# Image blocks with four-direction selective scans, convolution branch and FP8 feed-forward

A Trainium2 kernel in Tile, and a series of changes to it. Each change is traced through the code, then its result is given.

The kernel sends 16 images through two layers. `first`, `middle` and `final` are generators that issue projections, convolutions, norms and feed-forward as background work, while `scans` walks 32 phases of 288 steps. A step makes a decay on ScalarE into PSUM and an input product on GpSimd, runs the scan on VectorE, and multiplies by C on VectorE or GpSimd as a running load estimate decides. TensorE folds pairs of steps into one `py` accumulator per 16-step group, in the only `psy` slot, and `stored` copies it out and writes `s["y"]` over the sync queue. Each phase's background work is paced by `WORK` between steps 4 and 275, and a phase's scan reads what the previous phase's work put in DRAM. The code order inside `tc.manual_schedule()`, together with tile dependencies and slot counts, orders the engines.

## The inputs

The reference program's inputs, by name, type and shape:

~~~text
x: float32 [16, 48, 48, 96]
L0_conv_in_proj_w: float32 [384, 96]
L0_conv_conv_w: float32 [3, 3, 1, 192]
L0_conv_conv_b: float32 [192]
L0_conv_x_proj_w: float32 [4, 38, 192]
L0_conv_dt_proj_w: float32 [4, 192, 6]
L0_conv_dt_proj_b: float32 [4, 192]
L0_conv_A_log: float32 [4, 192, 16]
L0_conv_Ds: float32 [4, 192]
L0_conv_out_proj_w: float32 [96, 192]
L0_conv_e1_w: float32 [384, 192]
L0_conv_e1_b: float32 [384]
L0_conv_bn1_g: float32 [384]
L0_conv_bn1_b: float32 [384]
L0_conv_bn1_m: float32 [384]
L0_conv_bn1_v: float32 [384]
L0_conv_e2_w: float32 [3, 3, 1, 384]
L0_conv_e2_b: float32 [384]
L0_conv_bn2_g: float32 [384]
L0_conv_bn2_b: float32 [384]
L0_conv_bn2_m: float32 [384]
L0_conv_bn2_v: float32 [384]
L0_conv_e3_w: float32 [96, 384]
L0_conv_e3_b: float32 [96]
L0_conv_se1_w: float32 [48, 96]
L0_conv_se1_b: float32 [48]
L0_conv_se2_w: float32 [96, 48]
L0_conv_se2_b: float32 [96]
L0_ffn_W1: float32 [384, 96]
L0_ffn_b1: float32 [384]
L0_ffn_W2: float32 [96, 384]
L0_ffn_b2: float32 [96]
L1_conv_in_proj_w: float32 [384, 96]
L1_conv_conv_w: float32 [192, 1, 3, 3]
L1_conv_conv_b: float32 [192]
L1_conv_x_proj_w: float32 [4, 38, 192]
L1_conv_dt_proj_w: float32 [4, 192, 6]
L1_conv_dt_proj_b: float32 [4, 192]
L1_conv_A_logs: float32 [768, 16]
L1_conv_Ds: float32 [768]
L1_conv_out_norm_g: float32 [192]
L1_conv_out_norm_b: float32 [192]
L1_conv_out_proj_w: float32 [96, 192]
L1_ffn_W1: float32 [384, 96]
L1_ffn_b1: float32 [384]
L1_ffn_W2: float32 [96, 384]
L1_ffn_b2: float32 [96]
~~~

## The kernel

This version passes the check below.

~~~python
import collections
import inspect
import itertools
from contextlib import ExitStack
import numpy as np
import concourse.bass as bass
import concourse.tile as tile
from concourse import mybir
from concourse._compat import with_exitstack
from concourse.masks import make_identity
F32 = mybir.dt.float32
F16 = mybir.dt.float16
F8 = mybir.dt.float8e5
AF = mybir.ActivationFunctionType
ALU = mybir.AluOpType
AX = mybir.AxisListType
NB = 16
HW = 48
L = HW * HW
DM = 96
DI = 192
NS = 16
DR = 6
NT = L // 128
HID = 384
PW = HW + 2
SUB = 384
CH = 2 * SUB
NCH = L // CH
ND = 32
NG = 4
GROUPS = NS // NG
STEPS = 2 * NCH * 12 * GROUPS
SPARE = 1.0
_P = np.arange(128)
KK = np.stack([np.zeros(128, int), (_P >= 64).astype(int), np.ones(128, int)])
DD = np.stack([_P, 128 + _P % 64, _P])
DB = 128 + _P % 64
class Pack:
    def __init__(self):
        self.at, self.n, self.parts = {}, 0, []
    def add(self, name, a):
        a = np.asarray(a)
        a = a.reshape(a.shape[0], -1)
        self.at[name] = (self.n, a.shape[1], a.shape[0])
        self.n += a.shape[1]
        self.parts.append(a)
    def array(self):
        out = np.zeros((128, self.n), np.float32)
        for (at, width, rows), a in zip(self.at.values(), self.parts):
            out[:rows, at : at + width] = a
        return out
def pack_scan(pk, t, in_proj_w, conv_w, conv_b, x_proj_w, dt_proj_w, dt_proj_b, a_log, ds, out_w):
    wt = in_proj_w.T
    pk.add(t + "wxa", wt[:, :128])
    pk.add(t + "wxb", wt[:, DB])
    pk.add(t + "wza", wt[:, DI : DI + 128])
    pk.add(t + "wzb", wt[:, DI + 128 :])
    pairs = np.zeros((128, 6), np.float32)
    pairs[:64, :3], pairs[64:, :3], pairs[:64, 3:] = conv_w[128:, 0::3], conv_w[128:, 1::3], conv_w[128:, 2::3]
    pk.add(t + "cw", np.concatenate([conv_w[:128], pairs], 1))
    pk.add(t + "cb", np.stack([conv_b[:128], conv_b[DB]], 1))
    wbc = np.zeros((128, 3, 4, NS, 2), np.float32)
    wdt = np.zeros((128, 3, 4, DR), np.float32)
    dtw = np.zeros((4, DR, 2, 3, 128), np.float32)
    vec = np.zeros((128, 2, 3), np.float32)
    dsv = np.zeros((128, 2, 3), np.float32)
    al = np.zeros((ND, NG, 2, 3, 4, GROUPS), np.float32)
    for pair in range(2):
        for j in range(3):
            k = 2 * pair + KK[j]
            rows = x_proj_w[k, :, DD[j]]
            for kk in range(2):
                on = KK[j] == kk
                wdt[on, j, 2 * pair + kk] = rows[on, :DR]
                wbc[on, j, 2 * pair + kk, :, 0] = rows[on, DR : DR + NS]
                wbc[on, j, 2 * pair + kk, :, 1] = rows[on, DR + NS :]
                dtw[2 * pair + kk, :, pair, j, on] = dt_proj_w[k, DD[j]][on]
            vec[:, pair, j] = dt_proj_b[k, DD[j]]
            dsv[:, pair, j] = ds[k, DD[j]]
            rates = a_log[k, DD[j]].reshape(4, ND, GROUPS, NG)
            al[:, :, pair, j] = rates.transpose(1, 3, 0, 2)
    pk.add(t + "wbc", wbc)
    pk.add(t + "wdt", wdt)
    pk.add(t + "dtw", dtw.reshape(4 * DR, -1))
    pk.add(t + "dtb", vec)
    pk.add(t + "ds", dsv)
    pk.add(t + "al", al.reshape(128, -1))
    pk.add(t + "owa", out_w.T[:128])
    pk.add(t + "owb", out_w.T[128:])
def cols(v, n=3):
    return np.asarray(v).reshape(n, 128).T
def folds():
    return np.repeat(np.eye(ND, dtype=np.float32), NG, 0)
def sub(ap):
    return ap.rearrange("p (q f) -> p q f", f=SUB)
def img(ap, w=HW):
    return ap.rearrange("p (h w) -> p h w", w=w)
def swapped(ap):
    return ap.rearrange("p (w h) -> p h w", h=HW)
NQ = L // SUB
PQ = SUB // HW
TQ = SUB // 128
class Net:
    def __init__(self, ctx, tc, wpack, at, b2, ffw):
        self.tc, self.nc = tc, tc.nc
        nc = self.nc
        pool = lambda name, **kw: ctx.enter_context(tc.tile_pool(name=name, **kw))
        self.const = pool("const", bufs=1)
        self.dram = pool("dram", bufs=1, space=bass.MemoryType.DRAM)
        self.small = pool("small", bufs=2)
        self.sw = pool("sw", bufs=2)
        self.ps = pool("ps", bufs=2, space=bass.MemoryType.PSUM)
        self.psy = pool("psy", bufs=1, space=bass.MemoryType.PSUM)
        self.big = pool("big", bufs=6)
        self.one = pool("one", bufs=1)
        self.work = pool("work", bufs=2)
        self.pq = pool("pq", bufs=2, space=bass.MemoryType.PSUM)
        self.w = self.const.tile([128, wpack.shape[1]], F32, name="wpack_sb")
        self.at = at
        half = wpack.shape[1] // 2
        nc.sync.dma_start(self.w[:, :half], wpack[:, :half])
        nc.scalar.dma_start(self.w[:, half:], wpack[:, half:])
        self.ident = self.const.tile([128, 128], F32, name="ident")
        make_identity(nc, self.ident)
        self.ones = self.const.tile([128, 1], F32, name="ones")
        nc.vector.memset(self.ones, 1.0)
        self.centre = self.const.tile([128, 4, DI], F32, name="centre")
        nc.vector.memset(self.centre, -1.0 / DI)
        nc.vector.memset(self.centre[64:, 1, :], 0.0)
        nc.vector.memset(self.centre[:64, 2, :], 0.0)
        for k, n, at in ((0, slice(0, 128), 0), (1, slice(0, 64), 128), (2, slice(64, 128), 128), (3, slice(0, 128), 0)):
            c = self.centre[n, k, at : at + n.stop - n.start]
            nc.vector.tensor_tensor(c, c, self.ident[n, n], ALU.add)
        self.ident16 = self.const.tile([128, 128], F16, name="ident16")
        nc.vector.tensor_copy(self.ident16, self.ident)
        self.ones16 = self.const.tile([128, 128], F16, name="ones16")
        nc.vector.memset(self.ones16, 0.0)
        nc.vector.memset(self.ones16[:1, :], 1.0)
        self.eps = {}
        for e in (1e-6, 1e-5):
            self.eps[e] = self.const.tile([128, 1], F32, name=f"eps{len(self.eps)}")
            nc.vector.memset(self.eps[e], e)
        self.a, self.skip = {}, {}
        for t in ("l0", "l1"):
            a = self.const.tile([128, 2 * 12 * GROUPS], F32, name=t + "_a")
            nc.scalar.activation(a, self.get(t + "al"), AF.Exp)
            nc.vector.tensor_scalar_mul(a, a, -1.0)
            self.a[t] = a
            d = self.small.tile([128, 3], F32, name="dsum")
            dv = self.get(t + "ds")
            nc.vector.tensor_tensor(d, dv[:, 0:3], dv[:, 3:6], ALU.add)
            self.skip[t] = self.const.tile([128, 3, 128], F32, name=t + "_skip")
            for j in range(3):
                nc.vector.tensor_scalar_mul(self.skip[t][:, j, :], self.ident, d[:, j : j + 1])
        self.bn = {}
        for t, bias in (("bn1", "e1b"), ("bn2", "e2b")):
            s = self.const.tile([128, 3], F32, name=t + "_s")
            nc.scalar.activation(s, self.get(t + "v"), AF.Sqrt, bias=self.eps[1e-5])
            nc.vector.reciprocal(s, s)
            nc.vector.tensor_tensor(s, s, self.get(t + "g"), ALU.mult)
            b = self.const.tile([128, 3], F32, name=t + "_b")
            nc.vector.tensor_tensor(b, self.get(bias), self.get(t + "m"), ALU.subtract)
            nc.vector.tensor_tensor(b, b, s, ALU.mult)
            nc.vector.tensor_tensor(b, b, self.get(t + "b"), ALU.add)
            self.bn[t] = (s, b)
        self.ow1 = {}
        for v, name in (("g", "ong"), ("b", "onb")):
            for i, half in enumerate("ab"):
                n = (128, 64)[i]
                o = self.const.tile([n, DM], F32, name=f"ow{half}{v}")
                nc.vector.tensor_scalar_mul(o, self.get("l1ow" + half), self.get(name)[:n, i : i + 1])
                self.ow1[v, half] = o
        self.ff = {}
        for i, t in enumerate(("l0", "l1")):
            st = self.bigt([128, HID + 3 * DM], "st")
            nc.sync.dma_start(st, ffw[:, i])
            w8 = self.const.tile([128, HID + 3 * DM], F8, name=t + "_w8")
            nc.vector.tensor_copy(w8, st, saturate=False)
            b8 = self.small.tile([128, 3], F8, name="b8")
            nc.vector.tensor_copy(b8, self.get(t + "b1"), saturate=False)
            b1 = self.const.tile([128, 3], F32, name=t + "_b1")
            nc.vector.tensor_copy(b1, b8)
            b2s = self.bigt([128, DM], "b2s")
            nc.scalar.dma_start(b2s, b2[i : i + 1, :].broadcast_to([128, DM]))
            b28 = self.bigt([128, DM], "b28", F8)
            nc.vector.tensor_copy(b28, b2s, saturate=False)
            b2q = self.const.tile([128, TQ * DM], F16, name=t + "_b2")
            for k in range(TQ):
                nc.vector.tensor_copy(b2q[:, k * DM : (k + 1) * DM], b28)
            self.ff[t] = (w8, b1, b2q)
        self.taps = {}
        twice = self.bigt([128, 128], "twice")
        for i in range(2):
            nc.vector.tensor_tensor(
                twice[:, 64 * i : 64 * i + 64], self.ident[:, :64], self.ident[:, 64:], ALU.add
            )
        for name, w, at, of, n in (
            ("l0a", "l0cw", 0, self.ident, 9),
            ("l0b", "l0cw", 9, twice, 6),
            ("l1a", "l1cw", 0, self.ident, 9),
            ("l1b", "l1cw", 9, twice, 6),
            ("e0", "e2w", 0, self.ident, 9),
            ("e1", "e2w", 9, self.ident, 9),
            ("e2", "e2w", 18, self.ident, 9),
        ):
            dg = self.one.tile([128, 9, 128], F32, name="dg")
            nc.vector.memset(dg, 0.0)
            for k in range(n):
                nc.vector.tensor_scalar_mul(dg[:, k, :], of, self.get(w)[:, at + k : at + k + 1])
            d = self.dram.tile([128, 9 * 128], F32, name="taps_" + name)
            nc.sync.dma_start(d, dg.rearrange("p k m -> p (k m)"))
            self.taps[name] = d
        self.load = {"gp": 0.0, "ve": 0.0}
        self.s = []
        for i in range(2):
            d = lambda name, shape: self.dram.tile(shape, F32, name=f"{name}_{i}")
            self.s.append(
                {
                    "x": d("x", [128, NT * DM]),
                    "xt": d("xt", [DM, L]),
                    "u": [d(f"u{j}", [128, L]) for j in range(3)],
                    "y": [d(f"y{j}", [128, L]) for j in range(3)],
                    "bc": d("bc", [4 * NS, NCH * 2 * CH]),
                    "dd": {(p, j): d(f"dd{p}{j}", [128, NCH * 2 * CH]) for p in range(2) for j in range(3)},
                }
            )
    def get(self, name):
        at, width, rows = self.at[name]
        return self.w[:rows, at : at + width]
    def bigt(self, shape, name, dt=F32):
        return self.big.tile(shape, dt, name=name, tag="big")
    def pst(self, name="pst"):
        return self.pq.tile([128, 512], F32, name=name, tag="pq")
    def piped(self, n, weight, *stages, by=2):
        vals = [None] * n
        n2 = n // by
        assert n2 * by == n
        for t in range(n2 + len(stages) - 1):
            for k in reversed(range(len(stages))):
                for q in range(by * (t - k), by * (t - k + 1)) if 0 <= t - k < n2 else ():
                    vals[q] = stages[k](q, vals[q])
            yield weight
    def columns(self, weight, put, *terms, by=2):
        nc = self.nc
        def product(q, _):
            o = self.pst()
            for k, (w, y) in enumerate(terms):
                y = y(q) if callable(y) else img(y[:, q * SUB : (q + 1) * SUB])
                nc.tensor.matmul(
                    img(o[: w.shape[1], :SUB]), lhsT=w, rhs=y, start=(k == 0), stop=(k == len(terms) - 1)
                )
            return o
        yield from self.piped(NQ, weight, product, put, by=by)
    def gp(self, us):
        self.load["gp"] += us
    def ve(self, us):
        self.load["ve"] += us
    def norm(self, x, eps):
        nc = self.nc
        m = self.small.tile([128, NT], F32, name="m")
        nc.vector.tensor_reduce(m, x, AX.X, ALU.add)
        nc.vector.tensor_scalar_mul(m, m, -1.0 / DM)
        self.ve(2.4)
        yield 1
        xm = self.bigt([128, NT, DM], "xm")
        for i in range(NT):
            nc.scalar.activation(xm[:, i, :], x[:, i, :], AF.Identity, bias=m[:, i : i + 1])
            if i % 3 == 2:
                yield 0.8
        sq = self.bigt([128, NT, DM], "sq")
        for i in range(2):
            at = slice(i * NT // 2, (i + 1) * NT // 2)
            nc.scalar.activation(sq[:, at], xm[:, at], AF.Square)
            yield 0.8
        s = self.small.tile([128, NT], F32, name="s")
        nc.vector.tensor_reduce(s, sq, AX.X, ALU.add)
        self.ve(2)
        yield 1
        nc.scalar.activation(s, s, AF.Sqrt, bias=self.eps[eps], scale=1.0 / DM)
        yield 1.5
        r = self.small.tile([128, NT], F32, name="r")
        nc.vector.reciprocal(r, s)
        yield 1
        for i in range(NT):
            nc.scalar.activation(xm[:, i, :], xm[:, i, :], AF.Identity, scale=r[:, i : i + 1])
            if i % 3 == 2:
                yield 0.8
        return xm
    def channels_first(self, xn, dt, name):
        nc = self.nc
        xt = self.bigt([DM, L], name, dt)
        def turned(q, _):
            p = self.pst()
            for i in range(TQ):
                nc.tensor.transpose(p[:DM, i * 128 : (i + 1) * 128], xn[:, TQ * q + i, :], self.ident)
            return p
        def put(q, p):
            out = xt[:, q * SUB : (q + 1) * SUB]
            if dt == F32:
                nc.scalar.copy(out, p[:DM, :SUB])
            else:
                nc.scalar.activation(out, p[:DM, :SUB], AF.Identity, saturate=False)
        yield from self.piped(NQ, 0.9, turned, put)
        return xt
    def padded(self, name):
        nc = self.nc
        p = self.bigt([128, PW * PW], name)
        nc.gpsimd.memset(p[:, : PW + 1], 0.0)
        sides = p[:, PW - 2 : PW - 2 + PW * (PW - 1)].rearrange("p (r w) -> p r w", w=PW)
        nc.gpsimd.memset(sides[:, :, 0:3], 0.0)
        nc.gpsimd.memset(p[:, PW * (PW - 1) :], 0.0)
        return p
    def inside(self, p, q, x=1):
        return img(p, PW)[:, 1 + PQ * q : 1 + PQ + PQ * q, x : x + HW]
    def diagonals(self, name):
        dg = self.one.tile([128, 9, 128], F32, name="dg")
        self.nc.scalar.dma_start(dg.rearrange("p k m -> p (k m)"), self.taps[name])
        return dg
    def conv(self, p, dg, put, half=False):
        nc = self.nc
        if half:
            taps = [(k, 0, 128) for k in range(3)] + [(k, 2, 64) for k in range(3)]
        else:
            taps = [(*divmod(k, 3), 128) for k in range(9)]
        last = None
        for q in range(NQ):
            o = self.pst()
            for k, (i, j, n) in enumerate(taps):
                nc.tensor.matmul(
                    img(o[:, :SUB]),
                    lhsT=dg[:n, k, :],
                    rhs=img(p[:n], PW)[:, PQ * q + i : PQ * q + i + PQ, j : j + HW],
                    start=(k == 0),
                    stop=(k == len(taps) - 1),
                )
                if k == 5 and last is not None:
                    put(q - 1, last)
                if k % 3 == 2:
                    yield 1
            last = o
        yield 1
        put(NQ - 1, last)
        yield 0.6
    def before(self, t, s, x):
        nc = self.nc
        xn = yield from self.norm(x, 1e-6)
        xt = yield from self.channels_first(xn, F32, "xt")
        nc.sync.dma_start(s["xt"], xt)
        u = [None] * 3
        cb = self.get(t + "cb")
        for name, half in (("wxa", "a"), ("wxb", "b")):
            dg = self.diagonals(t + half)
            p = self.padded(name)
            def pixels(q, o):
                if half == "a":
                    nc.scalar.copy(self.inside(p, q), img(o[:, :SUB]))
                else:
                    nc.scalar.copy(self.inside(p[:64], q), img(o[:64, :SUB]))
                    nc.scalar.copy(self.inside(p[64:], q, 0), img(o[64:, :SUB]))
            yield from self.columns(0.9 if half == "a" else 1.2, pixels, (self.get(t + name), xt))
            if half == "a":
                u[0] = self.bigt([128, L], "u0")
                def put(q, o):
                    nc.scalar.activation(
                        u[0][:, q * SUB : (q + 1) * SUB], o[:, :SUB], AF.Identity, bias=cb[:, 0:1]
                    )
                yield from self.conv(p, dg, put)
                nc.scalar.activation(u[0], u[0], AF.Silu)
                yield 2
                nc.sync.dma_start(s["u"][0], u[0])
                u[2] = self.bigt([128, L], "u2")
                for i in range(3):
                    at = slice(i * HW // 3, (i + 1) * HW // 3)
                    nc.scalar.copy(swapped(u[2])[:, at], img(u[0])[:, at])
                    yield 1
                nc.sync.dma_start(s["u"][2], u[2])
            else:
                u[1] = self.bigt([128, L], "u1")
                def put(q, o):
                    nc.scalar.activation(
                        u[1][:64, q * SUB : (q + 1) * SUB], o[:64, :SUB], AF.Identity, bias=cb[:64, 1:2]
                    )
                    nc.scalar.activation(
                        swapped(u[1][64:])[:, PQ * q : PQ * q + PQ, :],
                        img(o[64:, :SUB]),
                        AF.Identity,
                        bias=cb[64:, 1:2],
                    )
                yield from self.conv(p, dg, put, True)
                nc.scalar.activation(u[1], u[1], AF.Silu)
                yield 2
                nc.sync.dma_start(s["u"][1], u[1])
        wbc = self.get(t + "wbc").rearrange("p (j m) -> p j m", j=3)
        wdt = self.get(t + "wdt").rearrange("p (j m) -> p j m", j=3)
        dts = self.bigt([4 * DR, L], "dts")
        def put(q, o):
            nc.scalar.copy(dts[:, q * SUB : (q + 1) * SUB], o[: 4 * DR, :SUB])
        yield from self.columns(1, put, *((wdt[:, j, :], u[j]) for j in range(3)), by=1)
        rows = {}
        def put(q, o):
            c, half = divmod(q, 2)
            if half == 0:
                rows[c] = self.work.tile([128, CH], F32, name="row", tag="w3")
            nc.scalar.copy(rows[c][:, half * SUB : (half + 1) * SUB], o[:, :SUB])
            if half == 1:
                to = s["bc"].rearrange("r (c w f) -> r c w f", c=NCH, w=2)[:, c]
                nc.sync.dma_start(to, rows[c])
        yield from self.columns(1, put, *((wbc[:, j, :], u[j]) for j in range(3)), by=1)
        dtw = self.get(t + "dtw").rearrange("p (a m) -> p a m", m=128)
        def inputs(pair, j, dl):
            to = s["dd"][pair, j].rearrange("p (c w f) -> p c w f", c=NCH, w=2)
            for c in range(NCH):
                du = self.work.tile([128, CH], F32, name="du", tag="w3")
                cs = slice(c * CH, (c + 1) * CH)
                nc.gpsimd.tensor_tensor(du, dl[:, cs], u[j][:, cs], ALU.mult)
                self.gp(1.82)
                if c == 0:
                    nc.sync.dma_start(to[:, :, 0, :], dl.rearrange("p (c f) -> p c f", c=NCH))
                nc.sync.dma_start(to[:, c, 1, :], du)
                yield
        beside = iter(())
        for pair in range(2):
            for j in range(3):
                col = 3 * pair + j
                dl = self.bigt([128, L], "dl")
                def put(q, o):
                    nc.scalar.activation(
                        dl[:, q * SUB : (q + 1) * SUB],
                        o[:, :SUB],
                        AF.Identity,
                        bias=self.get(t + "dtb")[:, col : col + 1],
                    )
                for w in self.columns(1, put, (dtw[:, col, :], dts)):
                    next(beside, None)
                    yield w
                nc.scalar.activation(dl, dl, AF.Softplus)
                yield 2
                beside = inputs(pair, j, dl)
        for _ in beside:
            yield 1.3
    def scans(self, phases):
        nc, tc = self.nc, self.tc
        steps = []
        for f, (t, s, _, _) in enumerate(phases):
            for pair in range(2):
                for c in range(NCH) if pair == 0 else reversed(range(NCH)):
                    for j in range(3):
                        for i in range(0, 4, 2):
                            for g in range(GROUPS):
                                steps += [(f, t, s, pair, c, j, i + k, g) for k in range(2)]
        rates = {t: a.rearrange("p (a b i g) -> p a b i g", a=2, b=3, i=4) for t, a in self.a.items()}
        todo = [work for _, _, work, _ in phases]
        total = [w for _, _, _, w in phases]
        given = [0.0] * len(phases)
        ds, bcs, firsts, cur, pys, hcs = {}, {}, {}, {}, {}, {}
        folds, done = collections.deque(), []
        kept = {"carry": None, "before": None, "here": True}
        def ready(f):
            assert f == 0 or todo[f - 1] is None, "what a scan reads is not written yet"
        def load_d(tile):
            f, t, s, pair, c, j, i, g = steps[tile // 2 * 2 * GROUPS + tile % 2]
            ready(f)
            d = self.sw.tile([128, 2, CH], F32, name="d", bufs=4)
            rows = s["dd"][pair, j][32 * i : 32 * i + 32, c * 2 * CH : (c + 1) * 2 * CH]
            nc.sync.dma_start(d.rearrange("p w f -> p (w f)"), rows.unsqueeze(1).broadcast_to([ND, NG, 2 * CH]))
            ds[tile] = d
        def load_bc(block, g):
            f, t, s, pair, c, j, i, _ = steps[block * 6 * GROUPS]
            ready(f)
            b = self.sw.tile([128, 2, CH], F32, name="bc", bufs=6)
            at = (2 * pair + KK[j][32 * i]) * NS + g * NG
            rows = s["bc"][at : at + NG, c * 2 * CH : (c + 1) * 2 * CH]
            nc.sync.dma_start(b.rearrange("p w f -> p (w f)"), rows.unsqueeze(0).broadcast_to([ND, NG, 2 * CH]))
            bcs[block, g] = b
        def load_first(group):
            f, t, s, pair, c, j, i, g = steps[group * 4 * GROUPS]
            ready(f)
            firsts[group] = self.sw.tile([128, CH], F32, name="first", bufs=1)
            nc.sync.dma_start(firsts[group], s["u" if pair == 0 else "y"][j][:, c * CH : (c + 1) * CH])
        def of(n):
            return ds[n // (2 * GROUPS) * 2 + n % 2], bcs[n // (6 * GROUPS), n // 2 % GROUPS]
        def decays(n):
            f, t, s, pair, c, j, i, g = steps[n]
            a = self.ps.tile([128, 2, 512], F32, name="a", tag="ps").rearrange("p q f -> p (q f)")[:, :CH]
            nc.scalar.activation(a, of(n)[0][:, 0, :], AF.Exp, scale=rates[t][:, pair, j, i, g : g + 1])
            cur["a", n] = a
        def added(n):
            d, bc = of(n)
            b = self.sw.tile([128, CH], F32, name="b", bufs=4)
            nc.gpsimd.tensor_tensor(b, d[:, 1, :], bc[:, 0, :], ALU.mult)
            cur["b", n] = b
        def folded(n, hcs):
            f, t, s, pair, c, j, i, g = steps[n]
            group = n // (4 * GROUPS)
            if (i, g) == (0, 0):
                py = self.psy.tile([128, 2, 512], F32, name="py")
                pys[group] = py
                first = firsts.pop(group)
                for q in range(2):
                    nc.tensor.matmul(
                        py[:, q, :SUB],
                        lhsT=self.skip[t][:, j, :] if pair == 0 else self.ident,
                        rhs=first[:, q * SUB : (q + 1) * SUB],
                        start=True,
                        stop=False,
                    )
                if (group + 1) * 4 * GROUPS % STEPS:
                    load_first(group + 1)
            py = pys[group]
            for q in range(2):
                for k in range(2):
                    nc.tensor.matmul(
                        py[32 * (i + k) : 32 * (i + k) + 32, q, :SUB],
                        lhsT=self.fold,
                        rhs=hcs[k][:, q * SUB : (q + 1) * SUB],
                        start=False,
                        stop=(g == GROUPS - 1),
                    )
            if (i, g) == (2, GROUPS - 1):
                done.append(group)
        def stored(group):
            f, t, s, pair, c, j, i, g = steps[group * 4 * GROUPS]
            yt = self.sw.tile([128, CH], F32, name="yt", bufs=1)
            nc.scalar.copy(sub(yt), pys.pop(group)[:, :, :SUB])
            nc.sync.dma_start(s["y"][j][:, c * CH : (c + 1) * CH], yt)
        def step(n):
            f, t, s, pair, c, j, i, g = steps[n]
            if (j, i, g) == (0, 0, 0):
                kept["before"] = kept["carry"] if c != (0, NCH - 1)[pair] else None
                kept["carry"] = self.sw.tile([128, 12 * GROUPS], F32, name="carry")
            way = (lambda ap: ap) if pair == 0 else (lambda ap: ap[:, ::-1])
            last = CH - 1 if pair == 0 else 0
            at = (4 * j + i) * GROUPS + g
            start = 0.0 if kept["before"] is None else kept["before"][:, at : at + 1]
            a, b, cc = cur.pop(("a", n)), cur.pop(("b", n)), of(n)[1][:, 1, :]
            load = self.load
            load["gp"] = max(load["gp"], load["ve"] - 4.0)
            here = load["gp"] + 2 * 1.82 > load["ve"] + 1.81 + SPARE
            load["gp"] += 1.82 if here else 2 * 1.82
            load["ve"] += 2.76 if here else 1.81
            h = a if here else self.sw.tile([128, CH], F32, name="h")
            nc.vector.tensor_tensor_scan(way(h), way(a), way(b), start, ALU.mult, ALU.add)
            hc = self.sw.tile([128, CH], F32, name="hc", bufs=6)
            def product():
                (nc.vector if here else nc.gpsimd).tensor_tensor(hc, h, cc, ALU.mult)
            if here:
                product()
                product = None
            if c != (NCH - 1, 0)[pair]:
                nc.scalar.copy(kept["carry"][:, at : at + 1], h[:, last : last + 1])
            hcs[n] = hc
            if n % 2:
                folds.append((n + (3 if not here else 1 if kept["here"] else 2), n - 1))
            kept["here"] = here
            return product
        blocks, tiles = len(steps) // (6 * GROUPS), len(steps) // GROUPS
        bc_at = collections.defaultdict(list)
        for block in range(blocks):
            for g, slot in enumerate((-16, -16, -6, -4)):
                at = block * 6 * GROUPS
                bc_at[at + (slot if at % STEPS else max(slot, -10))].append((block, g))
        for n in range(-4 * GROUPS - 2, len(steps) + 4):
            for block, g in bc_at.get(n, ()):
                load_bc(block, g)
            if (n + 8) % STEPS == 0 and n + 8 < len(steps):
                load_first((n + 8) // (4 * GROUPS))
            if (n + 2) % (2 * GROUPS) == 0:
                tile = (n + 2) // GROUPS + 2
                for k in range(tile, tile + 2):
                    if 0 <= k < tiles:
                        load_d(k)
            if 0 <= n < len(steps):
                f = n // STEPS
                share = (n % STEPS + 1 - START) / (END - START)
                here = 0
                while todo[f] is not None and (share >= 1 or given[f] < total[f] * share - (here > 0)):
                    w = next(todo[f], None)
                    if w is None:
                        todo[f] = None
                    else:
                        given[f] += w
                        here += w
            if done:
                stored(done.pop())
            product = step(n) if 0 <= n < len(steps) else None
            if 0 <= n + 2 < len(steps):
                decays(n + 2)
            if 0 <= n + 3 < len(steps):
                added(n + 3)
            if product:
                product()
            while folds and folds[0][0] <= n and not (done and folds[0][1] % (4 * GROUPS) == 0):
                _, m = folds.popleft()
                folded(m, (hcs.pop(m), hcs.pop(m + 1)))
    def loaded_y(self, s):
        y = []
        for j in range(3):
            y.append(self.bigt([128, L], f"y{j}"))
            self.nc.scalar.dma_start(y[j], s["y"][j])
        same = lambda yj: lambda q: img(yj[:, q * SUB : (q + 1) * SUB])
        turned = lambda yj: lambda q: swapped(yj)[:, q * PQ : (q + 1) * PQ]
        xt = self.bigt([DM, L], "xt")
        self.nc.scalar.dma_start(xt, s["xt"])
        return xt, y, same(y[0]), same(y[1]), turned(y[1]), turned(y[2])
    def merge(self, s):
        nc = self.nc
        xt, y, y0, y1, y1t, y2t = self.loaded_y(s)
        yield 2
        def put(q, o):
            nc.scalar.copy(y[0][:, q * SUB : (q + 1) * SUB], o[:, :SUB])
        yield from self.columns(0.85, put, (self.ident, y0), (self.ident, y2t), by=1)
        def put(q, o):
            nc.scalar.copy(y[1][:64, q * SUB : (q + 1) * SUB], o[:64, :SUB])
        yield from self.columns(0.85, put, (self.ident[:, :64], y1), (self.ident[:, 64:], y1t), by=1)
        return xt, y[0], y[1][:64]
    def gate(self, t, xt, ya, yb):
        nc = self.nc
        z = []
        for name, n in (("wza", 128), ("wzb", 64)):
            zi = self.bigt([n, L], name)
            z.append(zi)
            def put(q, o):
                nc.scalar.copy(zi[:, q * SUB : (q + 1) * SUB], o[:n, :SUB])
            yield from self.columns(0.9, put, (self.get(t + name), xt))
        for zi in z:
            nc.scalar.activation(zi, zi, AF.Silu)
        yield 3
        for c in range(NCH):
            for zi, y in zip(z, (ya, yb)):
                cs = slice(c * CH, (c + 1) * CH)
                nc.gpsimd.tensor_tensor(y[:, cs], y[:, cs], zi[:, cs], ALU.mult)
                self.gp(1.82)
                yield 0.8
        return z
    def branch(self, ya, yb, src):
        nc = self.nc
        s1, b1 = self.bn["bn1"]
        s2, b2 = self.bn["bn2"]
        t2 = self.bigt([DM, L], "t2")
        for m in range(3):
            dg = self.diagonals(f"e{m}")
            p = self.padded("e1")
            def pixels(q, o):
                nc.scalar.activation(
                    self.inside(p, q), img(o[:, :SUB]), AF.Relu, bias=b1[:, m : m + 1], scale=s1[:, m : m + 1]
                )
            ms = slice(m * 128, (m + 1) * 128)
            yield from self.columns(1.4, pixels, (self.get("e1a")[:, ms], ya), (self.get("e1c")[:, ms], yb))
            full = self.bigt([128, L], "tm")
            def put(q, o):
                nc.scalar.activation(
                    full[:, q * SUB : (q + 1) * SUB],
                    o[:, :SUB],
                    AF.Relu,
                    bias=b2[:, m : m + 1],
                    scale=s2[:, m : m + 1],
                )
            yield from self.conv(p, dg, put)
            def put(q, o):
                cs = slice(q * SUB, (q + 1) * SUB)
                if m == 0:
                    nc.scalar.activation(t2[:, cs], o[:DM, :SUB], AF.Identity, bias=self.get("e3b"))
                else:
                    nc.scalar.copy(t2[:, cs], o[:DM, :SUB])
            terms = [(self.get("e3w")[:, m * DM : (m + 1) * DM], full)]
            if m > 0:
                terms.append((self.ident[:DM, :DM], t2))
            yield from self.columns(0.9 if m == 0 else 1.4, put, *terms)
            if m == 1:
                x = self.tokens(src)
        mean = self.small.tile([DM, 1], F32, name="mean")
        nc.vector.tensor_reduce(mean, t2, AX.X, ALU.add)
        nc.vector.tensor_scalar_mul(mean, mean, 1.0 / L)
        self.ve(2.7)
        yield 1.5
        o = self.pst()
        nc.tensor.matmul(o[:48, :1], lhsT=self.get("se1w"), rhs=mean, start=True, stop=True)
        yield 1
        s48 = self.small.tile([48, 1], F32, name="s48")
        nc.scalar.activation(s48, o[:48, :1], AF.Relu, bias=self.get("se1b"))
        yield 1
        o = self.pst()
        nc.tensor.matmul(o[:DM, :1], lhsT=self.get("se2w"), rhs=s48, start=True, stop=True)
        yield 1
        s96 = self.small.tile([DM, 1], F32, name="s96")
        nc.scalar.activation(s96, o[:DM, :1], AF.Sigmoid, bias=self.get("se2b"))
        yield 1.5
        dg = self.small.tile([DM, DM], F32, name="dg96", bufs=1)
        nc.vector.tensor_scalar_mul(dg, self.ident[:DM, :DM], s96)
        yield 1
        return t2, dg, x
    def products(self, o, q, terms, start):
        for i in range(TQ):
            at = (TQ * q + i) * 128
            for k, (y, w) in enumerate(terms):
                self.nc.tensor.matmul(
                    o[:, i * DM : (i + 1) * DM],
                    lhsT=y[:, at : at + 128],
                    rhs=w,
                    start=start and k == 0,
                    stop=k == len(terms) - 1 and (start or i == TQ - 1),
                )
    def rows(self, x, q):
        return x[:, TQ * q : TQ * (q + 1), :].rearrange("p s c -> p (s c)")
    def add_out(self, x, terms, scaled=(), scale=None):
        nc = self.nc
        def first(q, _):
            o = self.pst()
            self.products(o, q, scaled, True)
            return o
        def times(q, o):
            y = self.work.tile([128, TQ * DM], F32, name="y2", tag="w3")
            for i in range(TQ):
                at, cs = TQ * q + i, slice(i * DM, (i + 1) * DM)
                nc.scalar.activation(y[:, cs], o[:, cs], AF.Identity, scale=scale[:, at : at + 1])
            return y
        def second(q, y):
            o = self.pst()
            for k, yk in enumerate([self.rows(x, q)] + ([] if y is None else [y])):
                nc.tensor.matmul(o[:, : TQ * DM], lhsT=self.ident, rhs=yk, start=k == 0, stop=False)
            self.products(o, q, terms, False)
            return o
        def put(q, o):
            nc.scalar.copy(self.rows(x, q), o[:, : TQ * DM])
        yield from self.piped(NQ, 1.7 if scaled else 1.2, *([first, times] if scaled else []), second, put, by=1)
    def centred(self, s):
        nc = self.nc
        xt, y, *parts = self.loaded_y(s)
        sqa, sqb = (self.bigt([n, L], "sq") for n in (128, 64))
        yield 2
        def put(n, into, sq):
            def put(q, o):
                cs = slice(q * SUB, (q + 1) * SUB)
                nc.scalar.activation(sq[:, cs], o[:n, :SUB], AF.Square)
                nc.scalar.copy(into[:n, cs], o[:n, :SUB])
            return put
        halves = [
            self.columns(1.7, put(n, into, sq), *((self.centre[:, k, at : at + n], p) for k, p in enumerate(parts)), by=1)
            for n, into, sq, at in ((128, y[0], sqa, 0), (64, y[1], sqb, 128))
        ]
        for weights in zip(*halves):
            yield from weights
        ya, yb = y[0], y[1][:64]
        o = self.pst()
        for i in range(NT):
            for k, sq in enumerate((sqa, sqb)):
                nc.tensor.matmul(
                    o[:, i : i + 1],
                    lhsT=sq[:, i * 128 : (i + 1) * 128],
                    rhs=self.ones[: sq.shape[0], :],
                    start=(k == 0),
                    stop=(k == 1),
                )
            if i % 3 == 2:
                yield 0.8
        yield 0.5
        r = self.small.tile([128, NT], F32, name="rt")
        nc.scalar.activation(r, o[:, :NT], AF.Sqrt, bias=self.eps[1e-5], scale=1.0 / DI)
        yield 1.5
        nc.vector.reciprocal(r, r)
        return xt, ya, yb, r
    def feed_forward(self, t, x):
        nc = self.nc
        w8, b1, b2 = self.ff[t]
        xn = yield from self.norm(x, 1e-5)
        xq = yield from self.channels_first(xn, F8, "xq")
        hq = self.bigt([128, 3, L], "hq", F8)
        h1 = {}
        def hidden(n, _):
            q, m = divmod(n, 3)
            o = self.pst()
            nc.tensor.matmul(
                o[:, :SUB],
                lhsT=w8[:DM, m * 128 : (m + 1) * 128],
                rhs=xq[:, q * SUB : (q + 1) * SUB],
                start=True,
                stop=True,
            )
            return o
        def rounded(n, o):
            q, m = divmod(n, 3)
            if m == 0:
                h1[q] = self.work.tile([128, 3, SUB], F16, name="h1", tag="w3")
            nc.scalar.copy(h1[q][:, m, :], o[:, :SUB])
            nc.scalar.activation(h1[q][:, m, :], h1[q][:, m, :], AF.Relu, bias=b1[:, m : m + 1])
        def packed(n, _):
            q, m = divmod(n, 3)
            if m == 2:
                nc.vector.tensor_copy(hq[:, :, q * SUB : (q + 1) * SUB], h1[q], saturate=False)
                self.ve(1)
        yield from self.piped(3 * NQ, 0.8, hidden, rounded, packed, by=1)
        def product(q, _):
            o = self.pst()
            for i in range(TQ):
                at = (TQ * q + i) * 128
                for m in range(3):
                    nc.tensor.matmul(
                        o[:, i * DM : (i + 1) * DM],
                        lhsT=hq[:, m, at : at + 128],
                        rhs=w8[:, HID + m * DM : HID + (m + 1) * DM],
                        start=(m == 0),
                        stop=(m == 2),
                    )
            return o
        y1 = self.bigt([128, NT, DM], "y1", F16)
        def half(q, o):
            nc.scalar.copy(self.rows(y1, q), o[:, : TQ * DM])
        yield from self.piped(NQ, 1, product, half)
        def biased(q, _):
            o = self.pst()
            nc.tensor.matmul(o[:, : TQ * DM], lhsT=self.ident16, rhs=self.rows(y1, q), start=True, stop=False)
            nc.tensor.matmul(o[:, : TQ * DM], lhsT=self.ones16, rhs=b2, start=False, stop=True)
            return o
        yield from self.piped(NQ, 0.9, biased, half)
        def added(q, _):
            o = self.pst()
            nc.tensor.matmul(o[:, : TQ * DM], lhsT=self.ident, rhs=self.rows(x, q), start=True, stop=False)
            nc.tensor.matmul(o[:, : TQ * DM], lhsT=self.ident16, rhs=self.rows(y1, q), start=False, stop=True)
            return o
        def put(q, o):
            nc.scalar.copy(self.rows(x, q), o[:, : TQ * DM])
        yield from self.piped(NQ, 0.9, added, put)
    def tokens(self, src):
        x = self.bigt([128, NT, DM], "xs")
        self.nc.scalar.dma_start(x, src)
        return x
    def first(self, i, src):
        x = self.tokens(src)
        yield 3
        yield from self.before("l0", self.s[i], x)
    def middle(self, i, src):
        nc, s = self.nc, self.s[i]
        xt, ya, yb = yield from self.merge(s)
        yield from self.gate("l0", xt, ya, yb)
        t2, dg, x = yield from self.branch(ya, yb, src)
        yield from self.add_out(x, [(ya, self.get("l0owa")), (yb, self.get("l0owb")), (t2, dg)])
        yield from self.feed_forward("l0", x)
        nc.sync.dma_start(s["x"], x.rearrange("p s c -> p (s c)"))
        yield from self.before("l1", s, x)
    def final(self, i, out):
        nc, s = self.nc, self.s[i]
        xt, ya, yb, r = yield from self.centred(s)
        x = self.tokens(s["x"].rearrange("p (s c) -> p s c", c=DM))
        za, zb = yield from self.gate("l1", xt, ya, yb)
        yield from self.add_out(
            x,
            [(za, self.ow1["b", "a"]), (zb, self.ow1["b", "b"])],
            [(ya, self.ow1["g", "a"]), (yb, self.ow1["g", "b"])],
            r,
        )
        yield from self.feed_forward("l1", x)
        nc.sync.dma_start(out, x)
WORK = {"first": 124.8, "middle": 303.0, "final": 109.4}
START, END = 4, 276
@with_exitstack
def metaformer_kernel(ctx: ExitStack, tc: tile.TileContext, x, wpack, at, b2, ffw, fold, out):
    nc = tc.nc
    net = Net(ctx, tc, wpack, at, b2, ffw)
    net.fold = net.const.tile([128, ND], F32, name="fold_sb")
    nc.scalar.dma_start(net.fold, fold)
    image = lambda ap, m: ap[m].rearrange("(s p) c -> p s c", p=128)
    first = lambda m: (net.first(m % 2, image(x, m)), WORK["first"])
    middle = lambda m: (net.middle(m % 2, image(x, m)), WORK["middle"])
    final = lambda m: (net.final(m % 2, image(out, m)), WORK["final"])
    phases = []
    def phase(t, m, *work):
        gens = [g for g, _ in work]
        phases.append((t, net.s[m % 2], itertools.chain(*gens), sum(w for _, w in work)))
    for m in range(0, NB, 2):
        phase("l0", m, *([final(m - 1)] if m else []), first(m + 1))
        phase("l0", m + 1, middle(m))
        phase("l1", m, middle(m + 1))
        phase("l1", m + 1, final(m), *([first(m + 2)] if m + 2 < NB else []))
    with tc.manual_schedule():
        for _ in first(0)[0]:
            pass
        net.scans(phases)
        for _ in final(NB - 1)[0]:
            pass
def packed(i):
    pk = Pack()
    for t, cw, al, ds in (
        ("l0", i["L0_conv_conv_w"].reshape(9, DI).T, "A_log", "Ds"),
        ("l1", i["L1_conv_conv_w"].reshape(DI, 9), "A_logs", "Ds"),
    ):
        g = lambda n: i[f"L{t[1]}_conv_{n}"]
        pack_scan(
            pk,
            t,
            g("in_proj_w"),
            cw,
            g("conv_b"),
            g("x_proj_w"),
            g("dt_proj_w"),
            g("dt_proj_b"),
            g(al).reshape(4, DI, NS),
            g(ds).reshape(4, DI),
            g("out_proj_w"),
        )
        pk.add(t + "b1", cols(i[f"L{t[1]}_ffn_b1"]))
    g = lambda n: i[f"L0_conv_{n}"]
    for t in ("bn1", "bn2"):
        for v in "gbmv":
            pk.add(t + v, cols(g(f"{t}_{v}")))
    pk.add("e1b", cols(g("e1_b")))
    pk.add("e2b", cols(g("e2_b")))
    pk.add("e1a", g("e1_w").T[:128])
    pk.add("e1c", g("e1_w").T[128:])
    pk.add("e2w", g("e2_w").reshape(9, 3, 128).transpose(2, 1, 0))
    pk.add("e3w", g("e3_w").T.reshape(3, 128, DM).transpose(1, 0, 2))
    pk.add("e3b", g("e3_b")[:, None])
    pk.add("se1w", g("se1_w").T)
    pk.add("se1b", g("se1_b")[:, None])
    pk.add("se2w", g("se2_w").T)
    pk.add("se2b", g("se2_b")[:, None])
    for n in ("g", "b"):
        v = i[f"L1_conv_out_norm_{n}"]
        pk.add("on" + n, np.stack([v[:128], np.concatenate([v[128:], np.zeros(64, np.float32)])], 1))
    ffw = np.zeros((128, 2, HID + 3 * DM), np.float32)
    for k in range(2):
        ffw[:DM, k, :HID] = i[f"L{k}_ffn_W1"].T
        ffw[:, k, HID:] = i[f"L{k}_ffn_W2"].T.reshape(3, 128, DM).transpose(1, 0, 2).reshape(128, 3 * DM)
    b2 = np.stack([i["L0_ffn_b2"], i["L1_ffn_b2"]])
    return pk, ffw, b2
def kernel(**inputs):
    import concourse.bacc as bacc
    from concourse.bass_utils import run_bass_kernel_spmd
    i = {k: np.asarray(v) for k, v in inputs.items()}
    pk, ffw, b2 = packed(i)
    x = np.ascontiguousarray(i["x"]).reshape(NB, L, DM)
    arrays = {
        "in_x_dram": x,
        "in_wpack_dram": pk.array(),
        "in_b2_dram": b2,
        "in_ffw_dram": ffw,
        "in_fold_dram": folds(),
    }
    nc = bacc.Bacc("TRN2", target_bir_lowering=False, num_devices=1)
    ap = {
        n: nc.dram_tensor(n, a.shape, mybir.dt.from_np(a.dtype), kind="ExternalInput").ap()
        for n, a in arrays.items()
    }
    out = nc.dram_tensor("out_0_dram", (NB, L, DM), F32, kind="ExternalOutput").ap()
    with tile.TileContext(nc) as tc:
        metaformer_kernel(
            tc,
            ap["in_x_dram"],
            ap["in_wpack_dram"],
            pk.at,
            ap["in_b2_dram"],
            ap["in_ffw_dram"],
            ap["in_fold_dram"],
            out,
        )
    r = run_bass_kernel_spmd(nc, [arrays], core_ids=[0])
    return r.results[0]["out_0_dram"].reshape(NB, HW, HW, DM)
~~~

## The check

Each version is built for the chip and then run in the instruction-level simulator with its race detector on. The run must end, and the outputs must be finite and agree with the reference within bounds. A version can fail by a data race (a PSUM bank conflict among them), a semaphore race, a deadlock, NaN or inf, wrong values, a read of memory that it has not written, or a refusal by the build. The simulator fills memory that was never written with NaN and refuses most reads of bytes that still belong to an earlier tile. Tile gives a tile its slot at its first write; tiles of one tag take their slots in the order in which the code first writes them, while other ready work may be reordered; a deadlock over slots is found when the kernel is built.

## Change 1, to the kernel above

~~~diff
--- before.py
+++ after.py
@@ -578,6 +578,7 @@
                     w = next(todo[f], None)
                     if w is None:
                         todo[f] = None
+                        print("phase", f, "given", given[f], "of", total[f], "at", n % STEPS)
                     else:
                         given[f] += w
                         here += w
@@ -823,11 +824,11 @@
         yield from self.piped(NQ, 0.9, added, put)
     def tokens(self, src):
         x = self.bigt([128, NT, DM], "xs")
-        self.nc.scalar.dma_start(x, src)
+        self.nc.sync.dma_start(x, src)
         return x
     def first(self, i, src):
         x = self.tokens(src)
-        yield 3
+        yield 4
         yield from self.before("l0", self.s[i], x)
     def middle(self, i, src):
         nc, s = self.nc, self.s[i]
@@ -851,7 +852,7 @@
         )
         yield from self.feed_forward("l1", x)
         nc.sync.dma_start(out, x)
-WORK = {"first": 124.8, "middle": 303.0, "final": 109.4}
+WORK = {"first": 123.7, "middle": 297.2, "final": 104.1}
 START, END = 4, 276
 @with_exitstack
 def metaformer_kernel(ctx: ExitStack, tc: tile.TileContext, x, wpack, at, b2, ffw, fold, out):
~~~

The change issues the load in `tokens` from `nc.sync` instead of `nc.scalar`, raises one yield in `first` from 3 to 4, lowers the three `WORK` totals and prints when a phase's work ends. Two things are to be checked: whether every wait of the `xs` load on the sync queue is met by instructions ahead of it, and whether each `todo[f]` is exhausted before `ready` is next asked.

`xs` comes from `big`, which has six slots. In `final` the six earlier tiles are three `y`, `xt` and two `sq`. `y2` is last read by the products of `centred` and both `sq` by the `self.ones` matmuls, all written before `x = self.tokens(`. In `branch` the call follows `m == 1`, when only `y[0]`, `y[1]` and `t2` have readers left. In `first` the preceding generator has ended. The source is an input, or `s["x"]`, whose store in `middle` stands earlier on the sync queue. So the load waits only for instructions before it in the code, and those read only tiles loaded before them. The queue may stall there, and then goes on.

`share` is `(n % STEPS + 1 - START) / (END - START)`, which reaches 272/272 at step 275. There the `while` runs until `next` gives `None`. The generators now yield 125.8, 303.0 and 109.4 against totals of 123.7, 297.2 and 104.1, so the surplus runs in that step. `ready` is first asked for the next phase at 278, by `load_bc` and `load_d`, and at 280 by `load_first`. Every `todo[f]` is `None` by then.

Verdict: it passes the check.

Result: the version passed the check.

## Change 2, to the kernel above

~~~diff
--- before.py
+++ after.py
@@ -315,7 +315,7 @@
         return img(p, PW)[:, 1 + PQ * q : 1 + PQ + PQ * q, x : x + HW]
     def diagonals(self, name):
         dg = self.one.tile([128, 9, 128], F32, name="dg")
-        self.nc.scalar.dma_start(dg.rearrange("p k m -> p (k m)"), self.taps[name])
+        self.nc.sync.dma_start(dg.rearrange("p k m -> p (k m)"), self.taps[name])
         return dg
     def conv(self, p, dg, put, half=False):
         nc = self.nc
@@ -334,14 +334,14 @@
                     start=(k == 0),
                     stop=(k == len(taps) - 1),
                 )
-                if k == 5 and last is not None:
+                if k == 2 and last is not None:
                     put(q - 1, last)
                 if k % 3 == 2:
-                    yield 1
+                    yield 0.95
             last = o
-        yield 1
+        yield 0.5
         put(NQ - 1, last)
-        yield 0.6
+        yield 0.8
     def before(self, t, s, x):
         nc = self.nc
         xn = yield from self.norm(x, 1e-6)
~~~

The change issues the load in `diagonals` from `nc.sync`, moves the previous block's `put` in `conv` from after tap 5 to after tap 2, and alters the weights `conv` yields. Two things are to be checked: whether each `pq` tile is read by `put` before its slot is needed again, and whether the `dg` load waits on the sync queue only for work issued before it.

`pq` has two slots, and one background generator runs at a time. In `conv` block q's `o` is first written at tap 0 while `last` holds block q-1. `put(q - 1, last)` now follows tap 2 of block q, and the next `self.pst()` is first written at tap 0 of block q+1, after that `put`. All taps of `last` were issued before tap 0 of block q, so ScalarE reads a closed sum in one bank while TensorE writes the other. The half form has six taps and also passes k == 2. The sixth block is read after the loop, so each tile is read before its slot returns.

`dg` has one slot in `one`. `diagonals` is called after the preceding `conv` has issued its last tap, and `self.taps[name]` was stored during setup. For its slot and its source the load thus waits only for setup's stores and for matmuls already written, whose own loads stand earlier in the code.

The weights now sum to 122.7 in `first` and 297.3 in `middle`, below `WORK`. The work runs out no later than step 275, where `share` is 1, and `ready` looks from 278.

Verdict: it passes the check.

Result: the version passed the check.

## Change 3, to the kernel above

~~~diff
--- before.py
+++ after.py
@@ -578,6 +578,7 @@
                     w = next(todo[f], None)
                     if w is None:
                         todo[f] = None
+                        print("phase", f, "given", given[f], "of", total[f], "at", n % STEPS)
                     else:
                         given[f] += w
                         here += w
@@ -590,7 +591,7 @@
                 added(n + 3)
             if product:
                 product()
-            while folds and folds[0][0] <= n and not (done and folds[0][1] % (4 * GROUPS) == 0):
+            while folds and folds[0][0] <= n:
                 _, m = folds.popleft()
                 folded(m, (hcs.pop(m), hcs.pop(m + 1)))
     def loaded_y(self, s):
@@ -851,7 +852,7 @@
         )
         yield from self.feed_forward("l1", x)
         nc.sync.dma_start(out, x)
-WORK = {"first": 124.8, "middle": 303.0, "final": 109.4}
+WORK = {"first": 123.7, "middle": 297.2, "final": 104.1}
 START, END = 4, 276
 @with_exitstack
 def metaformer_kernel(ctx: ExitStack, tc: tile.TileContext, x, wpack, at, b2, ffw, fold, out):
~~~

The change drops the condition on `done` from the loop that pops `folds`, lowers the three `WORK` totals and prints when a phase's work ends. Two things are to be checked: whether every `py` is read by `stored` before `folded` first writes the next group's `py` in the single `psy` slot, and whether each `todo[f]` is exhausted before `ready` is asked for the next phase.

A fold is queued at odd `n` with delay 3 when the step is not `here`, and delay 1 when it and its predecessor are. `here` lowers `gp` minus `ve` by 0.94 and the other case raises it by 1.83, so one GpSimd step is typically followed by two VectorE steps. Where steps 31, 32, 33 of a phase fall so, folds 30 and 32 are both due at 34. The loop now pops both: the first fills `done`, the second writes the next `py`. The only `psy` slot is held until `stored`, in iteration 35, after the background work.

In the last phase 104.1/272 per step puts a `centred` tick at 35. Half a's product reads `turned(y1)`, behind the waiting `py` matmul on TensorE. Half b's `put` overwrites `y[1][:64]` which that product reads, so ScalarE waits. `stored`'s copy is behind it, and ScalarE is a strict FIFO (the Trainium skill, "PSUM — Partial Sum Buffer"). The circle closes, and `load_first` waits for the single `first` slot those matmuls must read.

`todo[f]` empties at 275, before `ready` at 278; that place holds.

Verdict: it deadlocks.

Result: the version deadlocked.

~~~text
DeadlockException: Deadlock detected!
Tile py_139767 (needed by I-139768, InstMatmult from kernel.py::501) is waiting for a slot of tag 'py' (without tag= or offset=, a tile's tag is its name) of pool 'psy' (bufs=1); all of that tag's slots are held by py_139577.
Tile first_139770 (needed by I-139771, InstDMACopy from kernel.py::480) is waiting for a slot of tag 'first' (without tag= or offset=, a tile's tag is its name) of pool 'sw' (bufs=1); all of that tag's slots are held by first_139580.
If the tiles on a line above must be live at the same time, raise bufs= for their tag or give some of them another tag.
  line 946, in kernel: with tile.TileContext(nc) as tc:
~~~

## Change 4, to the kernel above

~~~diff
--- before.py
+++ after.py
@@ -578,6 +578,7 @@
                     w = next(todo[f], None)
                     if w is None:
                         todo[f] = None
+                        print("phase", f, "given", given[f], "of", total[f], "at", n % STEPS)
                     else:
                         given[f] += w
                         here += w
@@ -851,7 +852,7 @@
         )
         yield from self.feed_forward("l1", x)
         nc.sync.dma_start(out, x)
-WORK = {"first": 124.8, "middle": 303.0, "final": 109.4}
+WORK = {"first": 123.7, "middle": 297.2, "final": 104.1}
 START, END = 4, 276
 @with_exitstack
 def metaformer_kernel(ctx: ExitStack, tc: tile.TileContext, x, wpack, at, b2, ffw, fold, out):
~~~

The change lowers the three totals in `WORK` and adds a print of `given[f]`, `total[f]` and the step at which a phase's work ends. Two things are to be checked: whether each phase's generators are exhausted before `load_first`, `load_bc` or `load_d` calls `ready` for the next phase, and whether a phase's first read of `s["y"]` is issued after the previous phase's last `stored`.

`share` is `(n % STEPS + 1 - START) / (END - START)`; at step 275 that is 272/272. From there the `while` ignores `given[f]` and runs until `next` gives `None`. The generators' yields sum to 124.8, 303.0 and 109.4, above the new totals by 1.1, 5.8 and 5.3, so the remainder runs inside iteration 275. The next phase's loads come later. `load_bc` has its slot clamped to -10, which is step 278. `load_d` reaches tile 72 when (n + 2) / 4 + 2 = 72, also 278. `load_first` comes at 280. Each `ready` therefore finds `todo[f - 1]` set to `None`.

A phase's last pair ends at step 287, and its fold is due 1 to 3 steps later, at step 2 of the next phase in the slowest case. The guard on `done` stops only folds with `% (4 * GROUPS) == 0`, multiples of 16, and this one is 286, which leaves remainder 14. `stored` follows in the next iteration, no later than step 3. `share` is 0 at step 3 and first positive at step 4, whatever the total, so `loaded_y` is issued after that `stored`, and the dependency on `s["y"]` orders the two transfers. The print runs only in Python.

Verdict: it passes the check.

Result: the version passed the check.
